# Layer-norm statistics spread over the key steps of an attention period, the ones-row fill moved to the Pool engine, and the weight-scan counter given an initial credit

A Trainium2 kernel in raw Bass, reviewed for correctness before it was run.

## The reference

~~~python
import numpy as np
import jax
import jax.numpy as jnp
def _softmax(x, axis=-1):
    return jax.nn.softmax(x, axis=axis)
def _gelu(x):
    return jax.nn.gelu(x, approximate=True)
def _silu(x):
    return jax.nn.silu(x)
def _sigmoid(x):
    return jax.nn.sigmoid(x)
def _layernorm(x, axis=-1, eps=1e-05):
    m = jnp.mean(x, axis=axis, keepdims=True)
    v = jnp.var(x, axis=axis, keepdims=True)
    return (x - m) / jnp.sqrt(v + eps)
def _scatter_add(tgt, idx, src, axis=0):
    return tgt.at[idx].add(src)
def _segment_sum(src, seg, n):
    return jax.ops.segment_sum(src, seg, n)
kernel_name = 'mk_flamingo_gated_d1_seqx_r4_d4dccf'
def setup_inputs(seed: int=0):
    np.random.seed(seed)
    _w = jnp.asarray
    def _rec_inputs():
        import jax
        import jax.numpy as jnp
        _rk = jax.random.key(seed)
        x = 7.22e-05 + 1 * jax.random.normal(jax.random.fold_in(_rk, 1), (4, 512, 512), jnp.float32)
        _lenS = 512 - jax.random.randint(jax.random.fold_in(_rk, 7), (4,), 0, max(1, 512 // 4) + 1, jnp.int32)
        _lenS2 = 1601 - jax.random.randint(jax.random.fold_in(_rk, 8), (4,), 0, max(1, 1601 // 4) + 1, jnp.int32)
        _ctx_2048P = jax.random.normal(jax.random.fold_in(_rk, 11), (4, 16, 512), jnp.float32)
        _ctx_2048c = jax.random.dirichlet(jax.random.fold_in(_rk, 511), 0.3 * jnp.ones((16,), jnp.float32), (4, 1601))
        _ctx_2048t = jnp.einsum('bsk,bkd->bsd', _ctx_2048c, _ctx_2048P)
        _ctx_2048t = _ctx_2048t * jax.lax.rsqrt(jnp.mean(jnp.square(_ctx_2048t)) + 1e-12) * 0.953939
        ctx_2048 = 4.13588e-05 + 0.999923 * (_ctx_2048t + 0.3 * jax.random.normal(jax.random.fold_in(_rk, 611), (4, 1601, 512), jnp.float32))
        _g = jax.random.normal(jax.random.fold_in(_rk, 9001), (2, 1), jnp.float32)
        _g = jnp.sign(_g) * jnp.maximum(jnp.abs(_g), 1.0) + (_g == 0) * 1.0
        g_xattn = _g[0]
        g_ffn = _g[1]
        return (x, ctx_2048, g_xattn, g_ffn)
    x, ctx_2048, g_xattn, g_ffn = _rec_inputs()
    def _L0_xattn_setup():
        import math
        import jax, jax.numpy as jnp
        import numpy as np
        HEADS = 16
        MASKED_BIAS = -10000.0
        def _mha(q, k, v):
            B, Sq, D = q.shape
            Sk = k.shape[-2]
            hd = D // HEADS
            qh = q.reshape(B, Sq, HEADS, hd).transpose(0, 2, 1, 3)
            kh = k.reshape(B, Sk, HEADS, hd).transpose(0, 2, 1, 3)
            vh = v.reshape(B, Sk, HEADS, hd).transpose(0, 2, 1, 3)
            scores = jnp.einsum('bhqd,bhkd->bhqk', qh, kh) / math.sqrt(hd)
            qi = jnp.arange(Sq)[:, None] + (Sk - Sq)
            ki = jnp.arange(Sk)[None, :]
            causal = ki <= qi
            scores = jnp.where(causal[None, None], scores, jnp.asarray(MASKED_BIAS, scores.dtype))
            attn = jax.nn.softmax(scores, axis=-1)
            out = jnp.einsum('bhqk,bhkd->bhqd', attn, vh)
            return out.transpose(0, 2, 1, 3).reshape(B, Sq, D)
        key = jax.random.key(seed)
        kq, kk, kv = jax.random.split(key, 3)
        B, S, D = (4, 256, 512)
        q = jax.random.normal(kq, (B, S, D), dtype=jnp.float32)
        k = jax.random.normal(kk, (B, S, D), dtype=jnp.float32)
        v = jax.random.normal(kv, (B, S, D), dtype=jnp.float32)
        return {'q': q, 'k': k, 'v': v}
    _L0_xattn_all = _L0_xattn_setup()
    _L0_xattn_in = {k: v for k, v in _L0_xattn_all.items() if k in ()}
    del _L0_xattn_all
    def _L0_ffn_setup():
        import jax, jax.numpy as jnp
        import numpy as np
        def _sparsify_2to4(h):
            B, S, I = h.shape
            g = h.reshape(B, S, I // 4, 4)
            a = jnp.abs(g)
            _, idx = jax.lax.top_k(a, 2)
            pos = jnp.arange(4)
            mask = (pos == idx[..., 0:1]) | (pos == idx[..., 1:2])
            return (g * mask.astype(g.dtype)).reshape(B, S, I)
        key = jax.random.key(seed)
        k1, k2, k3, k4 = jax.random.split(key, 4)
        B, S, H, I = (4, 512, 512, 2048)
        x = jax.random.normal(k1, (B, S, H), dtype=jnp.float32)
        w_gate = jax.random.normal(k2, (H, I), dtype=jnp.float32) / np.sqrt(H)
        w_up = jax.random.normal(k3, (H, I), dtype=jnp.float32) / np.sqrt(H)
        w_down = jax.random.normal(k4, (I, H), dtype=jnp.float32) / np.sqrt(I)
        return {'x': x, 'w_gate': w_gate, 'w_up': w_up, 'w_down': w_down}
    _L0_ffn_all = _L0_ffn_setup()
    _L0_ffn_in = {k: v for k, v in _L0_ffn_all.items() if k in ('w_gate', 'w_up', 'w_down')}
    del _L0_ffn_all
    return {'x': x, 'ctx_2048': ctx_2048, 'g_xattn': g_xattn, 'g_ffn': g_ffn, 'L0_ffn_w_gate': _L0_ffn_in['w_gate'], 'L0_ffn_w_up': _L0_ffn_in['w_up'], 'L0_ffn_w_down': _L0_ffn_in['w_down']}
def reference(x, ctx_2048, g_xattn, g_ffn, L0_ffn_w_gate, L0_ffn_w_up, L0_ffn_w_down):
    import jax
    import jax.numpy as jnp
    def _L0_xattn_ref(q, k, v):
        import math
        import jax, jax.numpy as jnp
        import numpy as np
        HEADS = 16
        MASKED_BIAS = -10000.0
        def _mha(q, k, v):
            B, Sq, D = q.shape
            Sk = k.shape[-2]
            hd = D // HEADS
            qh = q.reshape(B, Sq, HEADS, hd).transpose(0, 2, 1, 3)
            kh = k.reshape(B, Sk, HEADS, hd).transpose(0, 2, 1, 3)
            vh = v.reshape(B, Sk, HEADS, hd).transpose(0, 2, 1, 3)
            scores = jnp.einsum('bhqd,bhkd->bhqk', qh, kh) / math.sqrt(hd)
            qi = jnp.arange(Sq)[:, None] + (Sk - Sq)
            ki = jnp.arange(Sk)[None, :]
            causal = ki <= qi
            scores = jnp.where(causal[None, None], scores, jnp.asarray(MASKED_BIAS, scores.dtype))
            attn = jax.nn.softmax(scores, axis=-1)
            out = jnp.einsum('bhqk,bhkd->bhqd', attn, vh)
            return out.transpose(0, 2, 1, 3).reshape(B, Sq, D)
        return _mha(q, k, v)
    def _L0_ffn_ref(x, w_gate, w_up, w_down):
        import jax, jax.numpy as jnp
        import numpy as np
        def _sparsify_2to4(h):
            B, S, I = h.shape
            g = h.reshape(B, S, I // 4, 4)
            a = jnp.abs(g)
            _, idx = jax.lax.top_k(a, 2)
            pos = jnp.arange(4)
            mask = (pos == idx[..., 0:1]) | (pos == idx[..., 1:2])
            return (g * mask.astype(g.dtype)).reshape(B, S, I)
        h = jax.nn.silu(jnp.einsum('bsh,hi->bsi', x, w_gate)) * jnp.einsum('bsh,hi->bsi', x, w_up)
        h_sparse = _sparsify_2to4(h)
        return jnp.einsum('bsi,ih->bsh', h_sparse, w_down)
    x = x + jnp.tanh(g_xattn[0]) * _L0_xattn_ref(_layernorm(x, axis=-1), ctx_2048, ctx_2048)
    x = x + jnp.tanh(g_ffn[0]) * _L0_ffn_ref(_layernorm(x, axis=-1), L0_ffn_w_gate, L0_ffn_w_up, L0_ffn_w_down)
    return x
_drawn_inputs = setup_inputs
def setup_inputs(seed=0):
    import zlib
    import numpy as np
    out = dict(_drawn_inputs(seed))
    spreads = {}
    factors = {}
    for name, (base, spread) in spreads.items():
        noise = np.random.default_rng([zlib.crc32(name.encode()), seed]).standard_normal(out[name].shape)
        drawn = base * np.exp(spread * noise) if base else spread * noise
        out[name] = jnp.asarray(drawn.astype(out[name].dtype))
    for name, factor in factors.items():
        out[name] = (out[name] * factor).astype(out[name].dtype)
    return out
~~~

## The kernel before

This version passed the check below.

Parts that the change does not touch are left out, as marked.

~~~python
from contextlib import ExitStack
import concourse.bass as bass
from concourse import mybir
F32 = mybir.dt.float32
F32R = mybir.dt.float32r
BF16 = mybir.dt.bfloat16
F16 = mybir.dt.float16
U32 = mybir.dt.uint32
ALU = mybir.AluOpType
ACT = mybir.ActivationFunctionType
AX = mybir.AxisListType
P = 128
HEADS = 16
HD = 32
EPS = 1e-5
MASKED = -1e30
S_BANKS = 2
M_BANKS = 3
P_RING = 8
def gated_cross_attention_ffn(nc, x, ctx_kv, g_xattn, g_ffn, w_gate, w_up, w_down, out):
    B, SQ, D = x.shape
    SK = ctx_kv.shape[1]
    INNER = w_gate.shape[1]
    QT = SQ // P
    HG = P // HD
    G = D // P
    UNITS = B * G
    KT = -(-SK // P)
    KLAST = SK - (KT - 1) * P
    SHIFT = SK - SQ
    SKP = SK + SK % 2
    SCALE = float(HD) ** -0.5
    VW = HD + 1
# ... lines 34 to 37 left out
    MASKW = P + 2
# ... lines 39 to 52 left out
    CHUNKS = [(t, a, w) for t in range(QT) for a, w in max_chunks(t)]
    NCH = len(CHUNKS)
    PER_T = [len(max_chunks(t)) for t in range(QT)]
    EXPS = 2 * KT
    GROUPS = -(-KT // 4)
    TG = GROUPS + 1
    STACK_DMAS = 2 * 3 * 2
    SCAN = G * INNER // 8
# ... lines 61 to 63 left out
    with ExitStack() as outer:
        def sem(name):
            return outer.enter_context(nc.semaphore(name))
        def keep(name, shape, dt=F32):
            return outer.enter_context(nc.sbuf_tensor(name, shape, dt))
        x_sb = keep("x_sb", [P, UNITS, QT, P])
        ident = keep("ident", [P, P])
        gates = keep("gates", [P, 2])
        tanhs = keep("tanhs", [P, 2])
        stats = keep("stats", [P, QT, 6])
        mv = keep("mv", [P, QT, 2])
        var = keep("var", [P, QT])
        root = keep("root", [P, QT])
        tmp_s = keep("tmp_s", [P, QT])
        mean = keep("mean", [P, B, QT])
        rstd = keep("rstd", [P, B, QT])
        w_raw = keep("w_raw", [P, 3, SCAN])
        inv_scale = keep("inv_scale", [P, 3])
        w_scale = keep("w_scale", [P, 3])
        w_loaded = [sem(f"w_loaded{i}") for i in range(3)]
        ln_chain = sem("ln_chain")
        rstd_ready = sem("rstd_ready")
        gates_loaded = sem("gates_loaded")
        tanh_ready = sem("tanh_ready")
        x_loaded = [sem("x_loaded_first"), sem("x_loaded_rest")]
        sp_passed = sem("sp_passed")
        pool_passed = sem("pool_passed")
        dve_passed = sem("dve_passed")
        NORM_LINKS = 14
        def norm_stats(dve, turn, b):
            done = [NORM_LINKS * turn]
            v, y, t = (w[:, :] for w in (var, root, tmp_s))
            def link(ins):
                ins.then_inc(ln_chain, 1)
                done[0] += 1
                dve.wait_ge(ln_chain, done[0])
            for n in range(QT):
                xs = x_sb[:, :, n, :].rearrange("p (b g) d -> p b g d", b=B)[:, b]
                last = dve.bn_stats(stats[:, n, :], xs)
            link(last)
            dve.sem_inc(dve_passed, 1)
            for n in range(QT):
                last = dve.bn_aggr(mv[:, n, :], stats[:, n, :])
            link(last)
            dve.tensor_copy(mean[:, b, :], mv[:, :, 0])
            link(dve.tensor_scalar(v, mv[:, :, 1], EPS, None, ALU.add))
            link(dve.reciprocal(t, v))
            link(dve.tensor_scalar(t.bitcast(U32), t.bitcast(U32), 1, None, ALU.logical_shift_right))
            link(dve.tensor_scalar(y, t, 0.97 * 2.0 ** 63.5, None, ALU.mult))
            for step in range(3):
                link(dve.tensor_tensor(t, y, y, ALU.mult))
                link(dve.scalar_tensor_tensor(t, t, -0.5, v, ALU.mult, ALU.mult))
                if step < 2:
                    link(dve.scalar_tensor_tensor(y, t, 1.5, y, ALU.add, ALU.mult))
            dve.scalar_tensor_tensor(rstd[:, b, :], t, 1.5, y, ALU.add, ALU.mult).then_inc(rstd_ready, 1)
        JB = INNER // SQ
        M = 4
        PIECES = 6 * JB
        ORDER = [(0, 0), (0, 1), *((j - k // 2, k) for j in range(1, JB) for k in range(3)), (JB - 1, 2)]
        w_rest = sem("w_rest")
        def load_piece(sp, q):
            j, kind, half = *ORDER[q // 2], q % 2
            if q >= 3:
                sp.wait_ge(w_rest, q - 2)
            dst = w_raw[:, q % 3, :].rearrange("p (a n) -> p a n", a=2)
            if kind < 2:
                w = (w_gate, w_up)[kind].rearrange("(c p) n -> p c n", p=P)
                src = w[:, 2 * half:2 * half + 2, SQ * j:SQ * j + SQ]
            else:
                src = w_down[SQ * j:SQ * j + SQ, :].rearrange("(p m) d -> p m d", m=M)[:, 2 * half:2 * half + 2, :]
            sp.dma_start(dst, src).then_inc(w_loaded[q % 3], 16)
        with ExitStack() as ctx:
            def sb(name, shape, dt=F32):
                return ctx.enter_context(nc.sbuf_tensor(name, shape, dt))
            def pb(name, shape, dt=F32):
                return ctx.enter_context(nc.psum_tensor(name, shape, dt))
# ... lines 140 to 144 left out
            qT_lo = sb("qT_lo", [P, SQ], F32R)
            k_stack = sb("k_stack", [3 * HD + 1, 4 * 2, SKP], F32R)
            q_stack = sb("q_stack", [3 * HD + 1, 4 * 2, SQ], F32R)
            xq = sb("xq", [P, 2, QT, P])
# ... lines 149 to 197 left out
            LOOPS = UNITS // 2 - 1
# ... lines 199 to 206 left out
            CUTS = [0, 2, 4, 5, 8, 11, 14, 17, 19, 21, 23, 24, 25, 26]
# ... lines 208 to 213 left out
            START_BANKS = [ps_t, ps_m, ps_s[0], ps_s[1], ps_t]
            START_CHUNKS = {14: 0, 17: 1, 20: 2, 22: 3, 24: 4}
            def turn_bank(v, i):
                return START_BANKS[i] if isinstance(v, int) and v < 2 else ps_t
            def max_reads_before(p, i):
                n = 2 * NCH
                last = i - M_BANKS if i >= M_BANKS else (n - 1 - (n - 1 - i) % M_BANKS) - n
                return n * p + last + 1 + M_BANKS
            TURN_STEPS = {0: {8: 0, 10: 1, 12: 2}, 1: {1: 3, 3: 4}}
            def join_step(p):
                return 7 if isinstance(p, int) and p == 0 else 0
            def row_steps(p):
                return (9, 10) if isinstance(p, int) and p == 0 else (4, 5)
            @block.sync
            def _(sp):
                for i, g in enumerate((g_xattn, g_ffn)):
                    sp.dma_start(gates[:, i:i + 1], g.rearrange("(a n) -> a n", a=1).partition_broadcast(P)
                                 ).then_inc(gates_loaded, 16)
                def load_kv(b, g, par):
                    src = ctx_v[b, g]
                    sp.dma_start(kv_sb[:, par, 0:KT - 1, :],
                                 src[0:(KT - 1) * P, :].rearrange("(t p) d -> p t d", p=P)
                                 ).then_inc(kv_loaded[par], 16)
                    sp.dma_start(kv_sb[0:KLAST, par, KT - 1, :], src[(KT - 1) * P:SK, :]
                                 ).then_inc(kv_loaded[par], 16)
                def load_x(b):
                    for g in range(G):
                        sp.dma_start(x_sb[:, b * G + g, :, :], x_v[:, b, g]).then_inc(x_loaded[min(b, 1)], 16)
                def scan_weights(n):
                    if not (isinstance(n, int) and n == 0):
                        sp.wait_ge(scan_read, 3 * n)
                        sp.sem_inc(sp_passed, 1)
                    for i, w in enumerate((w_gate, w_up, w_down)):
                        src = w.rearrange("a n -> (a n)").rearrange("(p n k) -> n p k", p=P, k=SCAN)
                        sp.dma_start(w_raw[:, i, :], src[n]).then_inc(scan_loaded, 16)
                def fill_stacks(v, par, r):
                    if not (isinstance(v, int) and v < 2):
                        sp.wait_ge(s_ready, EXPS * (2 * (v - 2) + r + 1))
                    for done, stack, parts in ((TG - 1, k_stack, (kT_hi, kT_hi, kT_lo)),
                                               (TG, q_stack, (qT_hi, qT_lo, qT_hi))):
                        sp.wait_ge(lo_ready, TG * v + done)
                        for j in (2 * r, 2 * r + 1):
                            for n, part in enumerate(parts):
                                sp.dma_start(stack[HD * n:HD * n + HD, 4 * par + j, :].bitcast(F32),
                                             part[HD * j:HD * j + HD, :].bitcast(F32)
                                             ).then_inc(stack_loaded[2 * par + r], 16)
                def free_kv(v):
                    sp.wait_ge(t_ready, TG * v + GROUPS)
                    sp.sem_inc(sp_passed, 1)
                    sp.wait_ge(v_ready, 2 * (v + 1))
                    sp.sem_inc(sp_passed, 1)
                load_kv(0, 0, 0)
                load_x(0)
# ... lines 267 to 273 left out
                fill_stacks(1, 1, 0)
                def period(it, c, more, left):
                    par, r = c // 2, c % 2
                    u = 2 * it + par
                    if r == 0 and (more or c == 0):
                        fill_stacks(u + 1, 1 - par, 1)
                    if c == 1:
                        scan_weights(it)
                    if r == 1 and more:
                        free_kv(u + 1)
                        if c == 1:
                            load_kv((it + 1) // 2, 2 * ((it + 1) % 2) + 1, 1)
                        else:
                            load_kv(((it + 2) // 2) % B, 2 * ((it + 2) % 2), 0)
                        fill_stacks(u + 2, par, 0)
                all_periods(sp, period)
                sp.wait_ge(scan_read, 24)
                for q in range(3):
                    load_piece(sp, q)
                sp.wait_ge(kv_loaded[0], 32 * (UNITS // 2 + 1))
            @block.gpsimd
            def _(pool):
                pool.memset(ident[:, :], 0.0)
                pool.memset(ident_b[:, :], 0.0)
                pool.memset(kT_hi[:, SK:SKP].bitcast(F32), 0.0)
                pool.memset(kT_lo[:, SK:SKP].bitcast(F32), 0.0)
                pool.memset(mask_k[:, :], 0.0)
                pool.memset(mask_q[:, :], 0.0).then_inc(consts_zero, 1)
                pool.wait_ge(consts_zero, 1)
                for m in (ident, ident_b):
                    pool.affine_select(out=m[:, :], in_=m[:, :], compare_op=ALU.not_equal, fill=1.0,
                                       base=0, pattern=[[-1, P]], channel_multiplier=1)
                pool.affine_select(out=mask_k[:, :], in_=mask_k[:, :], compare_op=ALU.is_gt, fill=MASKED,
                                   base=0, pattern=[[1, MASKW]], channel_multiplier=-1)
                pool.affine_select(out=mask_q[:, :], in_=mask_q[:, :], compare_op=ALU.is_gt, fill=MASKED,
                                   base=0, pattern=[[-1, P]], channel_multiplier=1).then_inc(consts_ready, 1)
                pool.memset(v_ones[:, :, :, :, :], 1.0)
                pool.memset(oT[:, :, :], 0.0).then_inc(consts_zero, 1)
                def copy_v(v, loads, par):
                    pool.wait_ge(kv_loaded[par], 32 * loads)
                    if not (isinstance(v, int) and v < 2):
                        pool.wait_ge(pv_done, 2 * EXPS * (v - 1) + P_RING)
                    pool.sem_inc(pool_passed, 1)
                    pool.tensor_copy(v_ones[:, par, 0:KT - 1, :, 0:HD],
                                     kv_sb[:, par, 0:KT - 1, :].rearrange("p t (h d) -> p t h d", h=HG)
                                     ).then_inc(v_ready, 1)
                    pool.tensor_copy(v_ones[0:KLAST, par, KT - 1, :, 0:HD],
                                     kv_sb[0:KLAST, par, KT - 1, :].rearrange("p (h d) -> p h d", h=HG)
                                     ).then_inc(v_ready, 1)
                pool.wait_ge(consts_zero, 2)
                copy_v(0, 1, 0)
                def period(it, c, more, left):
                    par = c // 2
                    if c == 0 or (c == 2 and more):
                        copy_v(2 * it + par + 1, it + 1 + par, 1 - par)
                all_periods(pool, period)
                pool.wait_ge(amax_ready, 1)
                pool.partition_all_reduce(amax_all[:, :], amax[:, :], P, bass.bass_isa.ReduceOp.max
                                          ).then_inc(amax_shared, 1)
            @block.scalar
            def _(act):
                act.sem_inc(exp_done, S_BANKS)
                act.sem_inc(o_copied, 1)
                act.wait_ge(gates_loaded, 32)
                act.activation(tanhs[:, :], gates[:, :], ACT.Tanh).then_inc(tanh_ready, 1)
                def round_hi(v, i):
                    act.wait_ge(t_ready, TG * v + i + 1)
                    if i < GROUPS:
                        w = min(512, SK - 512 * i)
                        act.activation(kT_hi[:, 512 * i:512 * i + w], turn_bank(v, i)[:, 0:w], ACT.Copy).then_inc(hi_ready, 1)
                    else:
                        act.activation(qT_hi[:, :], turn_bank(v, i)[:, :], ACT.Copy).then_inc(hi_ready, 1)
                def copy_row(p, c, hh):
                    act.wait_ge(row_ready, 2 * p + hh + 1)
                    act.activation(q_stack[3 * HD:3 * HD + 1, 2 * c + hh, :], ps_m[3 * HD:3 * HD + 1, :],
                                   ACT.Copy).then_inc(row_copied, 1)
                def copy_o(p, c):
# ... lines 351 to 359 left out
                for hh in range(2):
                    copy_row(0, 0, hh)
                def period(it, c, more, left):
                    p = 4 * it + c
                    u = 2 * it + c // 2
                    for kt in range(KT):
                        K, w = key_rows(kt), SQ - q_start(kt)
# ... lines 367 to 372 left out
                        if kt == 0:
                            if not (isinstance(p, int) and p == 0):
                                copy_o(p - 1, (c + 3) % 4)
                        if more and kt in TURN_STEPS[c % 2]:
                            if TURN_STEPS[c % 2][kt] == 0:
                                for r in range(2):
                                    act.wait_ge(stack_loaded[2 * (1 - c // 2) + r],
                                                16 * STACK_DMAS * (it + 1 + c // 2))
                            round_hi(u + 2, TURN_STEPS[c % 2][kt])
                        if left and kt in row_steps(p):
                            copy_row(p + 1, (c + 1) % 4, row_steps(p).index(kt))
                all_periods(act, period)
                copy_o(4 * LOOPS + 3, 3)
            @block.vector
            def _(dve):
                dve.sem_inc(max_read, M_BANKS)
                dve.memset(ps_o[:, :], 0.0)
                dve.memset(k_stack[3 * HD:3 * HD + 1, :, :].bitcast(F32), 1.0).then_inc(ones_row, 1)
                def unit_norms(turn, b):
                    dve.wait_ge(rstd_ready, turn + 1)
                    for dst, src in ((mean_u, mean), (rstd_u, rstd)):
                        dve.tensor_copy(
                            dst[:, :, :].rearrange("p (b g) t -> p b g t", b=B)[:, b],
                            src[:, b, :].unsqueeze(1).to_broadcast([P, G, QT])
                            ).then_inc(unit_stats, 1)
                def norm_q(v, par, tiles):
                    for t in tiles:
                        last = dve.tensor_scalar(xq[:, par, t, :], x_sb[:, v, t, :], mean_u[:, v, t:t + 1],
                                                 rstd_u[:, v, t:t + 1], ALU.subtract, ALU.mult)
                    if QT - 1 in tiles:
                        last.then_inc(xq_ready, 1)
                def rest_lo(v, i):
                    dve.wait_ge(hi_ready, TG * v + i + 1)
                    if i < GROUPS:
                        s = slice(512 * i, min(SK, 512 * i + 512))
                        dve.tensor_tensor(kT_lo[:, s], turn_bank(v, i)[:, 0:s.stop - s.start], kT_hi[:, s].bitcast(F32),
                                          ALU.subtract).then_inc(lo_ready, 1)
                    else:
                        dve.tensor_tensor(qT_lo[:, :], turn_bank(v, i)[:, :], qT_hi[:, :].bitcast(F32),
                                          ALU.subtract).then_inc(lo_ready, 1)
# ... lines 413 to 426 left out
                def add_attention(p, c, u):
                    o = ps_m[:, :].rearrange("p (t w) -> p t w", t=QT)
                    dve.wait_ge(ot_ready, p + 3)
                    dve.reciprocal(den_inv[:, :, :], o[:, :, HD:HD + 65:64]).then_inc(tail_chain, 1)
                    dve.wait_ge(tail_chain, 2 * p + 1)
                    for hh in range(2):
                        last = dve.scalar_tensor_tensor(
                            att[:, :, hh, :], o[:, :, 64 * hh:64 * hh + HD], tanhs[:, 0:1],
                            den_inv[:, :, hh:hh + 1].to_broadcast([P, QT, HD]), ALU.mult, ALU.mult)
                    last.then_inc(tail_chain, 1)
                    dve.wait_ge(tail_chain, 2 * p + 2)
                    xs = x_sb[:, u, :, 64 * (c % 2):64 * (c % 2) + 64]
                    dve.tensor_tensor(xs, xs, att[:, :, :, :].rearrange("p t h d -> p t (h d)"),
                                      ALU.add).then_inc(x_added, 1)
                for i in range(GROUPS):
                    rest_lo(0, i)
                dve.wait_ge(x_loaded[0], 16 * G)
                norm_stats(dve, 0, 0)
                unit_norms(0, 0)
                dve.wait_ge(unit_stats, 2)
                norm_q(0, 0, range(QT))
                rest_lo(0, GROUPS)
                for i in range(2 * NCH):
                    read_max(0, 0, i)
                    if i < QT:
                        norm_q(1, 1, (i,))
                    if i in START_CHUNKS:
                        rest_lo(1, START_CHUNKS[i])
                join_max(0, 0)
                dve.wait_ge(tanh_ready, 1)
                NORM_STEPS = [4, 6, 7, 9]
                def read_scan(n, i):
                    dve.wait_ge(scan_loaded, 48 * (n + 1))
                    dve.tensor_reduce(amax_part[:, i, n, :], w_raw[:, i, :], AX.X, ALU.max,
                                      apply_absolute_value=True).then_inc(scan_read, 1)
                def join_scans():
                    dve.wait_ge(scan_read, 24)
                    dve.tensor_reduce(amax[:, :], amax_part[:, :, :, 0], AX.X, ALU.max).then_inc(amax_ready, 1)
                def weight_scales():
                    dve.wait_ge(amax_shared, 1)
                    dve.tensor_scalar(amax[:, :], amax_all[:, :], 1e-30, None, ALU.max).then_inc(scale_chain, 1)
                    dve.wait_ge(scale_chain, 1)
                    dve.tensor_scalar(pow2[:, :].bitcast(U32), amax[:, :].bitcast(U32), 0x7F800000, None,
                                      ALU.bitwise_and).then_inc(scale_chain, 1)
                    dve.wait_ge(scale_chain, 2)
                    dve.tensor_scalar(inv_scale[:, :], pow2[:, :], 2.0 ** -14, None, ALU.mult
                                      ).then_inc(scale_chain, 1)
                    dve.wait_ge(scale_chain, 3)
                    dve.reciprocal(w_scale[:, :], inv_scale[:, :]).then_inc(scale_chain, 1)
                def period(it, c, more, left):
                    p = 4 * it + c
                    u = 2 * it + c // 2
                    if c == 2 and not more:
                        join_scans()
                    if c == 3 and not more:
                        weight_scales()
                        norm_stats(dve, LOOPS + 1, B - 2)
                    for kt in range(KT):
                        if left and kt == join_step(p):
                            join_max(p + 1, (c + 1) % 4)
                        for chunk in chunks_at(p, c, kt, left):
                            read_max(*chunk)
                        if kt == 2:
                            prev = 2 * it - 1 if c == 0 else 2 * it + (c - 1) // 2
                            if not (isinstance(p, int) and p == 0):
                                add_attention(p - 1, (c + 3) % 4, prev)
                        if more and kt in TURN_STEPS[c % 2]:
                            rest_lo(u + 2, TURN_STEPS[c % 2][kt])
                        if c % 2 == 0 and more and kt in NORM_STEPS:
                            if kt == NORM_STEPS[0]:
                                dve.wait_ge(unit_stats, 2 * ((it + 1) // 2 + 1) if not isinstance(it, int) else 2)
                            norm_q((u + 2) % UNITS, c // 2, (NORM_STEPS.index(kt),))
                        if c == 1 and kt in (6, 8, 10):
                            read_scan(it, (6, 8, 10).index(kt))
                        if c == 3 and more and kt == 8:
                            dve.wait_ge(x_loaded[1], 16 * G * (B - 1))
                            norm_stats(dve, it + 1, (it + 1) % B)
                            unit_norms(it + 1, (it + 1) % B)
                all_periods(dve, period)
                add_attention(4 * LOOPS + 3, 3, 2 * LOOPS + 1)
            @block.tensor
            def _(pe):
                pe.sem_inc(pv_done, P_RING)
                pe.sem_inc(ot_ready, 2)
                pe.wait_ge(consts_ready, 1)
                pe.wait_ge(ones_row, 1)
                def turn(v, loads, par, i):
                    bank = turn_bank(v, i)
                    if not (isinstance(v, int) and v < 2):
                        pe.wait_ge(lo_ready, TG * v + i)
                    elif i == TG - 1 or v == 1:
                        pe.wait_ge(lo_ready, TG * v + 1 if i == TG - 1 else TG)
                    if i < GROUPS:
                        pe.wait_ge(kv_loaded[par], 32 * loads)
                        for t in range(4 * i, min(KT, 4 * i + 4)):
                            K = key_rows(t)
                            last = pe.transpose(bank[:, P * (t % 4):P * (t % 4) + K], kv_sb[0:K, par, t, :],
                                                ident[0:K, 0:K])
                    else:
                        pe.wait_ge(xq_ready, v + 1)
                        for t in range(QT):
                            last = pe.transpose(bank[:, P * t:P * t + P], xq[:, par, t, :], ident[:, :])
                    last.then_inc(t_ready, 1)
                def score_max(p, c, i):
# ... lines 531 to 534 left out
                    masked = n + 1 == NCH or CHUNKS[n + 1][0] != t
                    last = pe.matmul(bank[:, 0:w], q_stack[0:3 * HD, 2 * c + hh, P * t:P * t + P],
                                     k_stack[0:3 * HD, 2 * c + hh, a:a + w], start=True, stop=True)
                    if masked:
                        last = pe.matmul(bank[:, w - P:w], ident_b[:, :], mask_q[:, :], start=False, stop=True,
# ... lines 540 to 547 left out
                def score(p, c, kt, hh, left):
# ... lines 549 to 551 left out
                    if left == 2 or (left == 1 and e < 4):
                        pe.wait_ge(exp_done, EXPS * p + e + 1)
                        if left == 1 and e == 2:
                            pe.wait_ge(max_read, 8 * NCH * (LOOPS + 1) + M_BANKS)
                    else:
                        pe.wait_ge(exp_done, EXPS * p + e - 1)
# ... lines 558 to 564 left out
                    last.then_inc(s_ready, 1)
                def values(p, c, kt, hh, unit=None):
                    K, q0, e = key_rows(kt), q_start(kt), 2 * kt + hh
                    pe.wait_ge(exp_done, EXPS * p + e + 1 + S_BANKS)
# ... lines 569 to 579 left out
                                            ident[0:64 + VW, 0:64 + VW])
                    last.then_inc(ot_ready, 1)
                for i in range(TG):
                    turn(0, 1, 0, i)
                pe.wait_ge(stack_loaded[0], 16 * STACK_DMAS)
                for i in range(2 * NCH):
                    score_max(0, 0, i)
                    if i in START_CHUNKS:
                        turn(1, 1, 1, START_CHUNKS[i])
                pe.wait_ge(lo_ready, 2 * TG)
                max_row(0, 0, 0)
                pe.wait_ge(row_copied, 1)
                max_row(0, 0, 1)
                def period(it, c, more, left):
                    p = 4 * it + c
                    u = 2 * it + c // 2
                    first = isinstance(p, int) and p == 0
                    if left == 2:
                        if first:
                            pe.wait_ge(stack_loaded[1], 16 * STACK_DMAS)
                        else:
                            pe.wait_ge(stack_loaded[(c + 2) % 4], 16 * STACK_DMAS * (it + 1 + c // 2))
                    for kt in range(KT):
                        chunks = chunks_at(p, c, kt, left)
# ... lines 604 to 611 left out
                        score(p, c, kt, 1, left)
                        if more and kt in TURN_STEPS[c % 2]:
                            turn(u + 2, it + 2, c // 2, TURN_STEPS[c % 2][kt])
                        if kt == 2 and not first:
                            turn_o(p - 1, (c + 3) % 4)
# ... lines 617 to 638 left out
        with ExitStack() as ctx:
            def sb(name, shape, dt=F32):
                return ctx.enter_context(nc.sbuf_tensor(name, shape, dt))
            def pb(name, shape, dt=F32):
                return ctx.enter_context(nc.psum_tensor(name, shape, dt))
            IT = JB * M
            X_SCALE = 256.0
            HID_SCALE = 2.0 ** -50
# ... lines 647 to 706 left out
            XT_BANKS = [ps_g[0], ps_u[0], ps_g[1], ps_u[1]]
            @block.sync
            def _(sp):
                for q in range(3, PIECES):
                    load_piece(sp, q)
                def store(b):
                    for t in range(QT):
                        sp.wait_ge(y_ready, QT * b + t + 1)
                        sp.sem_inc(sp_passed, 1)
                        xv = x_sb[:, :, t, :].rearrange("p (b g) d -> p b g d", b=B)
                        sp.dma_start(out_v[b, t].rearrange("p (g d) -> p g d", g=G), xv[:, b]).then_inc(y_stored, 16)
                with sp.Fori(0, B) as b:
                    store(b)
                sp.wait_ge(y_stored, 16 * B * QT)
            @block.scalar
            def _(act):
# ... lines 723 to 762 left out
            def _(dve):
                def norm_tokens(b, tiles):
                    if 0 in tiles and not is_batch(b, 0):
                        dve.wait_ge(xt_turned, G * b)
                    for t in tiles:
                        dve.tensor_scalar(xn[:, t, :, :],
                                          x_sb[:, :, t, :].rearrange("p (b g) d -> p b g d", b=B)[:, b],
                                          mean[:, b, t:t + 1], rstd[:, b, t:t + 1], ALU.subtract, ALU.mult).then_inc(xn_ready, 1)
                def turned_lo(b):
                    for c in range(G):
                        dve.wait_ge(xt_hi_ready, G * b + c + 1)
                        dve.scalar_tensor_tensor(xT_lo[:, c, :], XT_BANKS[c][:, :], X_SCALE, xT_hi[:, c, :],
                                                 ALU.mult, ALU.subtract).then_inc(xt_lo_ready, 1)
                def split(q):
                    kind, hi, lo = weights_of(q)
# ... lines 778 to 808 left out
                def add_down(b, tiles):
                    for t in tiles:
                        dve.wait_ge(down_ready, QT * b + t + 1)
                        xv = x_sb[:, :, t, :].rearrange("p (b g) d -> p b g d", b=B)[:, b]
                        dve.scalar_tensor_tensor(xv, ps_d[t][:, :].rearrange("p (g d) -> p g d", g=G),
                                                 out_scale[:, 0:1], xv, ALU.mult, ALU.add).then_inc(y_ready, 1)
                def batch(b):
                    first = is_batch(b, 0)
# ... lines 817 to 823 left out
                    for i in range(IT):
# ... lines 825 to 827 left out
                        dve.scalar_tensor_tensor(silu[:, s, :], silu[:, s, :], 1.0, ps_g[s][:, :],
                                                 ALU.add, ALU.mult).then_inc(silu_ready, 1)
                        dve.wait_ge(silu_ready, n + 1)
                        dve.wait_ge(up_ready, n + 1)
                        if not (first and i < 2):
                            dve.wait_ge(hid_lo_ready, n - 1)
                        dve.scalar_tensor_tensor(hid[:, s, :], silu[:, s, :], HID_SCALE, ps_u[s][:, :],
                                                 ALU.mult, ALU.mult).then_inc(hid_ready, 1)
                        dve.wait_ge(hid_hi_ready, n + 1)
                        dve.tensor_tensor(hid_lo[:, i % M, :], hid[:, s, :], hid_hi[:, i % M, :],
                                          ALU.subtract).then_inc(hid_lo_ready, 1)
                        if first:
                            for q in pieces_after(i):
                                split(q)
                        if first and i == STATS_TILE:
                            norm_stats(dve, LOOPS + 2, B - 1)
                        if not first and i in ADD_TILES:
                            add_down(b - 1, ADD_TILES[i])
                        if not is_batch(b, B - 1) and i in NORM_TILES:
                            norm_tokens(b + 1, NORM_TILES[i])
                        if i == IT - 1 and not is_batch(b, B - 1):
                            turned_lo(b + 1)
                        if i % M == M - 1:
                            select(JB * b + i // M)
                STATS_TILE = 10
                ADD_TILES = {2: (0, 1), 4: (2,), 5: (3,)}
                NORM_TILES = {12: (0, 1), 13: (2, 3)}
                dve.tensor_scalar(tanh_scale[:, :], inv_scale[:, 0:1], 0.5 / X_SCALE, None, ALU.mult
                                  ).then_inc(factors, 1)
                dve.tensor_scalar(out_scale[:, :], inv_scale[:, 0:1], inv_scale[:, 1:2],
                                  0.5 / (X_SCALE * X_SCALE * HID_SCALE), ALU.mult, ALU.mult).then_inc(factors, 1)
                dve.wait_ge(factors, 2)
                dve.tensor_scalar(out_scale[:, :], out_scale[:, :], inv_scale[:, 2:3], tanhs[:, 1:2],
                                  ALU.mult, ALU.mult).then_inc(factors, 1)
                dve.wait_ge(factors, 3)
                all_batches(dve, batch)
                add_down(B - 1, range(QT))
            @block.tensor
            def _(pe):
                def down(b, j, behind=None):
                    k = JB * b + j
                    pe.wait_ge(kept_ready, k + 1)
# ... lines 870 to 886 left out
                def turn_x(b):
                    pe.wait_ge(xn_ready, QT * (b + 1))
                    for c in range(G):
                        if not is_batch(b, 0):
                            pe.wait_ge(hid_ready if c % 2 else silu_ready, IT * b - 1 + c // 2)
                        for t in range(QT):
                            last = pe.transpose(XT_BANKS[c][:, P * t:P * t + P], xn[:, t, c, :], ident[:, :])
                        last.then_inc(xt_turned, 1)
                def batch(b):
# ... lines 896 to 899 left out
                    for i in range(IT):
# ... lines 901 to 903 left out
                        if first and m == 0:
                            pe.wait_ge(w_rest, 6 * j + 2 - (2 if j else 0))
                        for w_hi, w_lo, bank, read, ready in ((wg_hi, wg_lo, ps_g[s], silu_ready, gate_ready),
                                                              (wu_hi, wu_lo, ps_u[s], hid_ready, up_ready)):
                            if not (first and i < 2):
                                pe.wait_ge(read, n - 1)
                            if first and m == 0 and bank is ps_u[0]:
                                pe.wait_ge(w_rest, 6 * j + 4 - (2 if j else 0))
                            cols = slice(SQ * j + m, SQ * j + SQ, M)
                            for c in range(G):
# ... lines 914 to 927 left out
_INS = ["x", "ctx_2048", "g_xattn", "g_ffn", "L0_ffn_w_gate", "L0_ffn_w_up", "L0_ffn_w_down"]
def kernel(**inputs):
# ... lines 930 to 935 left out
    for name in _INS:
        a = _np.ascontiguousarray(inputs[name])
        arrays[f"in_{name}_dram"] = a
        args.append(nc.dram_tensor(f"in_{name}_dram", a.shape, _mybir.dt.from_np(a.dtype), kind="ExternalInput").ap())
    shape = _np.asarray(inputs["x"]).shape
    y = nc.dram_tensor("out_0_dram", shape, _mybir.dt.float32, kind="ExternalOutput").ap()
# ... lines 942 to 945 left out
~~~

## The change

The layer-norm statistics for the next batch were one long burst on the vector engine at a single key step of every fourth period. The change cuts them into `NORM_PARTS` pieces, one per key step, so that the maximum reads and rounding remainders in the same queue are not held up. The fill of the ones row of `k_stack` goes to Pool, and the tensor engine waits for it only before the first work that needs it. `scan_read` starts with a credit of 3, and its waits are raised by the same amount.

~~~diff
--- before.py
+++ after.py
@@ -88,35 +88,39 @@
         x_loaded = [sem("x_loaded_first"), sem("x_loaded_rest")]
         sp_passed = sem("sp_passed")
         pool_passed = sem("pool_passed")
         dve_passed = sem("dve_passed")
-        NORM_LINKS = 14
-        def norm_stats(dve, turn, b):
-            done = [NORM_LINKS * turn]
+        NORM_PARTS = QT + 4
+        NORM_LINKS = [0] * QT + [1, 6, 9, 12, 14]
+        def norm_part(dve, turn, b, i):
+            done = [NORM_LINKS[-1] * turn + NORM_LINKS[i]]
             v, y, t = (w[:, :] for w in (var, root, tmp_s))
             def link(ins):
                 ins.then_inc(ln_chain, 1)
                 done[0] += 1
                 dve.wait_ge(ln_chain, done[0])
-            for n in range(QT):
-                xs = x_sb[:, :, n, :].rearrange("p (b g) d -> p b g d", b=B)[:, b]
-                last = dve.bn_stats(stats[:, n, :], xs)
-            link(last)
-            dve.sem_inc(dve_passed, 1)
-            for n in range(QT):
-                last = dve.bn_aggr(mv[:, n, :], stats[:, n, :])
-            link(last)
-            dve.tensor_copy(mean[:, b, :], mv[:, :, 0])
-            link(dve.tensor_scalar(v, mv[:, :, 1], EPS, None, ALU.add))
-            link(dve.reciprocal(t, v))
-            link(dve.tensor_scalar(t.bitcast(U32), t.bitcast(U32), 1, None, ALU.logical_shift_right))
-            link(dve.tensor_scalar(y, t, 0.97 * 2.0 ** 63.5, None, ALU.mult))
-            for step in range(3):
+            if i < QT:
+                xs = x_sb[:, :, i, :].rearrange("p (b g) d -> p b g d", b=B)[:, b]
+                last = dve.bn_stats(stats[:, i, :], xs)
+                if i == QT - 1:
+                    link(last)
+                    dve.sem_inc(dve_passed, 1)
+            elif i == QT:
+                for n in range(QT):
+                    last = dve.bn_aggr(mv[:, n, :], stats[:, n, :])
+                link(last)
+                dve.tensor_copy(mean[:, b, :], mv[:, :, 0])
+                link(dve.tensor_scalar(v, mv[:, :, 1], EPS, None, ALU.add))
+                link(dve.reciprocal(t, v))
+                link(dve.tensor_scalar(t.bitcast(U32), t.bitcast(U32), 1, None, ALU.logical_shift_right))
+                link(dve.tensor_scalar(y, t, 0.97 * 2.0 ** 63.5, None, ALU.mult))
+            else:
                 link(dve.tensor_tensor(t, y, y, ALU.mult))
                 link(dve.scalar_tensor_tensor(t, t, -0.5, v, ALU.mult, ALU.mult))
-                if step < 2:
+                if i < NORM_PARTS - 1:
                     link(dve.scalar_tensor_tensor(y, t, 1.5, y, ALU.add, ALU.mult))
-            dve.scalar_tensor_tensor(rstd[:, b, :], t, 1.5, y, ALU.add, ALU.mult).then_inc(rstd_ready, 1)
+                else:
+                    dve.scalar_tensor_tensor(rstd[:, b, :], t, 1.5, y, ALU.add, ALU.mult).then_inc(rstd_ready, 1)
         JB = INNER // SQ
         M = 4
         PIECES = 6 * JB
         ORDER = [(0, 0), (0, 1), *((j - k // 2, k) for j in range(1, JB) for k in range(3)), (JB - 1, 2)]
@@ -240,9 +244,9 @@
                     for g in range(G):
                         sp.dma_start(x_sb[:, b * G + g, :, :], x_v[:, b, g]).then_inc(x_loaded[min(b, 1)], 16)
                 def scan_weights(n):
                     if not (isinstance(n, int) and n == 0):
-                        sp.wait_ge(scan_read, 3 * n)
+                        sp.wait_ge(scan_read, 3 * n + 3)
                         sp.sem_inc(sp_passed, 1)
                     for i, w in enumerate((w_gate, w_up, w_down)):
                         src = w.rearrange("a n -> (a n)").rearrange("(p n k) -> n p k", p=P, k=SCAN)
                         sp.dma_start(w_raw[:, i, :], src[n]).then_inc(scan_loaded, 16)
@@ -286,9 +290,9 @@
                         else:
                             load_kv(((it + 2) // 2) % B, 2 * ((it + 2) % 2), 0)
                         fill_stacks(u + 2, par, 0)
                 all_periods(sp, period)
-                sp.wait_ge(scan_read, 24)
+                sp.wait_ge(scan_read, 24 + 3)
                 for q in range(3):
                     load_piece(sp, q)
                 sp.wait_ge(kv_loaded[0], 32 * (UNITS // 2 + 1))
             @block.gpsimd
@@ -320,8 +324,9 @@
                     pool.tensor_copy(v_ones[0:KLAST, par, KT - 1, :, 0:HD],
                                      kv_sb[0:KLAST, par, KT - 1, :].rearrange("p (h d) -> p h d", h=HG)
                                      ).then_inc(v_ready, 1)
                 pool.wait_ge(consts_zero, 2)
+                pool.memset(k_stack[3 * HD:3 * HD + 1, :, :].bitcast(F32), 1.0).then_inc(ones_row, 1)
                 copy_v(0, 1, 0)
                 def period(it, c, more, left):
                     par = c // 2
                     if c == 0 or (c == 2 and more):
@@ -386,9 +391,9 @@
             @block.vector
             def _(dve):
                 dve.sem_inc(max_read, M_BANKS)
                 dve.memset(ps_o[:, :], 0.0)
-                dve.memset(k_stack[3 * HD:3 * HD + 1, :, :].bitcast(F32), 1.0).then_inc(ones_row, 1)
+                dve.sem_inc(scan_read, 3)
                 def unit_norms(turn, b):
                     dve.wait_ge(rstd_ready, turn + 1)
                     for dst, src in ((mean_u, mean), (rstd_u, rstd)):
                         dve.tensor_copy(
@@ -440,9 +445,10 @@
                                       ALU.add).then_inc(x_added, 1)
                 for i in range(GROUPS):
                     rest_lo(0, i)
                 dve.wait_ge(x_loaded[0], 16 * G)
-                norm_stats(dve, 0, 0)
+                for i in range(NORM_PARTS):
+                    norm_part(dve, 0, 0, i)
                 unit_norms(0, 0)
                 dve.wait_ge(unit_stats, 2)
                 norm_q(0, 0, range(QT))
                 rest_lo(0, GROUPS)
@@ -459,9 +465,9 @@
                     dve.wait_ge(scan_loaded, 48 * (n + 1))
                     dve.tensor_reduce(amax_part[:, i, n, :], w_raw[:, i, :], AX.X, ALU.max,
                                       apply_absolute_value=True).then_inc(scan_read, 1)
                 def join_scans():
-                    dve.wait_ge(scan_read, 24)
+                    dve.wait_ge(scan_read, 24 + 3)
                     dve.tensor_reduce(amax[:, :], amax_part[:, :, :, 0], AX.X, ALU.max).then_inc(amax_ready, 1)
                 def weight_scales():
                     dve.wait_ge(amax_shared, 1)
                     dve.tensor_scalar(amax[:, :], amax_all[:, :], 1e-30, None, ALU.max).then_inc(scale_chain, 1)
@@ -479,9 +485,10 @@
                     if c == 2 and not more:
                         join_scans()
                     if c == 3 and not more:
                         weight_scales()
-                        norm_stats(dve, LOOPS + 1, B - 2)
+                        for i in range(NORM_PARTS):
+                            norm_part(dve, LOOPS + 1, B - 2, i)
                     for kt in range(KT):
                         if left and kt == join_step(p):
                             join_max(p + 1, (c + 1) % 4)
                         for chunk in chunks_at(p, c, kt, left):
@@ -497,20 +504,20 @@
                                 dve.wait_ge(unit_stats, 2 * ((it + 1) // 2 + 1) if not isinstance(it, int) else 2)
                             norm_q((u + 2) % UNITS, c // 2, (NORM_STEPS.index(kt),))
                         if c == 1 and kt in (6, 8, 10):
                             read_scan(it, (6, 8, 10).index(kt))
-                        if c == 3 and more and kt == 8:
+                        if c == 3 and more and 0 <= kt - 3 < NORM_PARTS:
                             dve.wait_ge(x_loaded[1], 16 * G * (B - 1))
-                            norm_stats(dve, it + 1, (it + 1) % B)
+                            norm_part(dve, it + 1, (it + 1) % B, kt - 3)
+                        if c == 3 and more and kt == 3 + NORM_PARTS:
                             unit_norms(it + 1, (it + 1) % B)
                 all_periods(dve, period)
                 add_attention(4 * LOOPS + 3, 3, 2 * LOOPS + 1)
             @block.tensor
             def _(pe):
                 pe.sem_inc(pv_done, P_RING)
                 pe.sem_inc(ot_ready, 2)
                 pe.wait_ge(consts_ready, 1)
-                pe.wait_ge(ones_row, 1)
                 def turn(v, loads, par, i):
                     bank = turn_bank(v, i)
                     if not (isinstance(v, int) and v < 2):
                         pe.wait_ge(lo_ready, TG * v + i)
@@ -585,8 +592,9 @@
                 for i in range(2 * NCH):
                     score_max(0, 0, i)
                     if i in START_CHUNKS:
                         turn(1, 1, 1, START_CHUNKS[i])
+                pe.wait_ge(ones_row, 1)
                 pe.wait_ge(lo_ready, 2 * TG)
                 max_row(0, 0, 0)
                 pe.wait_ge(row_copied, 1)
                 max_row(0, 0, 1)
@@ -839,9 +847,10 @@
                         if first:
                             for q in pieces_after(i):
                                 split(q)
                         if first and i == STATS_TILE:
-                            norm_stats(dve, LOOPS + 2, B - 1)
+                            for part in range(NORM_PARTS):
+                                norm_part(dve, LOOPS + 2, B - 1, part)
                         if not first and i in ADD_TILES:
                             add_down(b - 1, ADD_TILES[i])
                         if not is_batch(b, B - 1) and i in NORM_TILES:
                             norm_tokens(b + 1, NORM_TILES[i])
~~~

## The check

The check is the build for the chip, then a run in the instruction-level simulator with its race detector on. The run must end, and the outputs must be finite and agree with the reference within bounds. The ways it can end:

A. it passes
B. a data race: two accesses to the same memory (SBUF, PSUM or DRAM) that nothing orders, a PSUM bank conflict among them
C. a semaphore race: a wait that different increments can meet, or an increment or clear that is not ordered with a wait and can change what the wait sees
D. deadlock or hang: instructions wait on each other for ever, whether the build finds the cycle, the simulator stops, or the run times out
E. NaN or inf turns up in an output or on the way
F. wrong values: finite, but they differ from the reference by more than the check allows
G. a read of memory that was never written or still holds another tile's data, or an access out of bounds
H. the build refuses the kernel: no space, an operand or instruction that the hardware rules do not allow, or a check of the builder such as low-precision accumulation
I. the chip stops the program with an error

## The review, before the run

Sizes used: QT = 4, KT = 13, G = 4, B = 4, UNITS = 16, LOOPS = 7, TG = 5, NORM_PARTS = 8.

**`ln_chain` counts.** Safe. The offsets are `[0,0,0,0,1,6,9,12,14]`. Part 3 links once, part 4 five times, parts 5 and 6 three times each, part 7 twice, for a total of 14 as before. Each RAW on `var`, `root` and `tmp_s` inside and across the parts still has a link. `rstd_ready` still rises once per turn.

**Steps.** Safe. Parts run at kt 3 to 10 and `unit_norms` at kt 11, below KT = 13. The next `norm_q` waits on `unit_stats` in the following period.

**`scan_read`.** Safe. It gets 3 + 8·3 = 27. The waits `3 * n + 3` and `24 + 3` all moved, and reads of scan n cannot start before SP passes its wait.

**`ones_row`.** Safe. Pool writes row 96 only; the stack DMAs write rows 0–95 and `score_max` reads `0:3 * HD`. PE waits before `max_row` and before any score.

**`ps_o` memset.** PE no longer learns of it through `ones_row`. However, `pe.wait_ge(lo_ready, 2 * TG)` is met by later vector instructions, so it is still ordered.

**`x_sb`: least trust.** Its writer in this phase is `add_attention`, at kt == 2 of each period, whose last instruction is `tensor_tensor(xs, xs, att...)` with `x_added`. The new reader is `bn_stats` of part 0, at kt == 3 of c == 3. Do they touch the same bytes?

- At c = 3 the added unit is `prev` = 2·it + 1. The batch read is (it + 1) % 4.
- it = 0..4: units 1, 3, 5, 7, 9 (batches 0, 0, 1, 1, 2) against batches 1, 2, 3, 0, 1. Disjoint.
- it = 5: unit 11, in batch 2, against batch 2. Overlap, columns 0–63.
- it = 6: unit 13, in batch 3, against batch 3. Overlap.

The values from those two turns do not matter, because turns LOOPS + 1 and LOOPS + 2 compute these batches again. The accesses still happen.

Both run on the vector engine. The Trainium skill's VectorE page says program order and the drain do not make a same-engine read-after-write safe. The kernel follows this elsewhere, for example with `ln_chain`, `tail_chain` and `unit_stats`.

No visible vector wait on `x_added` stands between the add and the read. The other candidates for an indirect order are:

- `read_max` at kt 3. If `CUTS` is indexed by kt, it holds chunks 5, 6, 7. With M_BANKS = 3 their matmuls depend on reads 2, 3, 4, all issued before the add.
- `rest_lo(u + 2, 4)` waits on `hi_ready`. That goes back through ACT to PE's `turn`, which needs `lo_ready` from `rest_lo(u + 2, 3)` at kt 1, again before the add.
- `tail_chain` 2p+2 comes before the add itself.
- `x_loaded[1]` was met long ago.

The first indirect proof is at kt 4: chunk 8's matmul waits for read 5, issued after the add. The old place, kt == 8, was therefore covered by the maximum traffic without a wait of its own. Parts 1–3 at kt 4–6 are covered too; part 0 at kt 3 is not. A wait on `x_added`, or a start at kt 4 (the last part at 11, `unit_norms` at 12), would close it.

Two things could save it. An omitted line of `read_max` might wait on its own engine, or the detector might accept vector program order. The self-waits throughout the kernel argue against the second.

**Deadlock.** The earlier `x_loaded[1]` wait needs only loads that SP appears to issue before the periods. No new cycle was found.

**Build and numerics.** The Pool memset covers one partition from 96, 8·1602 fp32 elements, through the same bitcast as before. The arithmetic is unchanged.

Chances: A 0.29, B 0.61, C 0.03, D 0.02, E 0.01, F 0.01, G 0.01, H 0.02, I 0.00.

Forecast: B.

## The result

The version failed with a data race.

~~~text
RaceCondition: Serialization hazard (Pool instruction with Q7 core 0 writing SBUF partitions 96-111 then Pool instruction with Q7 core 6 writing SBUF partitions 96-111): the earlier instruction is Pool instruction #18 and engine Pool is only synchronized with Pool instructions through #17 when the current instruction issues; two Q7 cores both reading, or both writing, the same 16 SBUF partitions at the same time can corrupt data and hang the Pool engine (seen on trn2 hardware). Make the Pool engine wait for the earlier instruction's completion before it issues the current one.
Earlier instruction:
I-368 :  PL Memset wait:S[consts_zero]>=2 out=[dt.float32@k_stack_set+1230336:[[12816, 1], [1, 12816]]] mode=Const constant=1065353216  update:S[ones_row]++1
Current instruction:
I-371 :  PL TensorCopy out=[dt.float32@v_ones_set:[[3536, 128], [34, 48], [1, 32]]] in=[dt.float32@kv_sb_set:[[3328, 128], [1, 1536]]]  update:S[v_ready]++1
~~~

## The repair

A later version passed the same check. Against the failing version:

~~~diff
--- before.py
+++ after.py
@@ -238,21 +238,20 @@
                     sp.dma_start(kv_sb[:, par, 0:KT - 1, :],
                                  src[0:(KT - 1) * P, :].rearrange("(t p) d -> p t d", p=P)
                                  ).then_inc(kv_loaded[par], 16)
                     sp.dma_start(kv_sb[0:KLAST, par, KT - 1, :], src[(KT - 1) * P:SK, :]
                                  ).then_inc(kv_loaded[par], 16)
                 def load_x(b):
                     for g in range(G):
                         sp.dma_start(x_sb[:, b * G + g, :, :], x_v[:, b, g]).then_inc(x_loaded[min(b, 1)], 16)
                 def scan_weights(n):
-                    if not (isinstance(n, int) and n == 0):
-                        sp.wait_ge(scan_read, 3 * n + 3)
-                        sp.sem_inc(sp_passed, 1)
+                    sp.wait_ge(scan_read, 3 * n + 3)
+                    sp.sem_inc(sp_passed, 1)
                     for i, w in enumerate((w_gate, w_up, w_down)):
                         src = w.rearrange("a n -> (a n)").rearrange("(p n k) -> n p k", p=P, k=SCAN)
                         sp.dma_start(w_raw[:, i, :], src[n]).then_inc(scan_loaded, 16)
                 def fill_stacks(v, par, r):
                     if not (isinstance(v, int) and v < 2):
                         sp.wait_ge(s_ready, EXPS * (2 * (v - 2) + r + 1))
                     for done, stack, parts in ((TG - 1, k_stack, (kT_hi, kT_hi, kT_lo)),
                                                (TG, q_stack, (qT_hi, qT_lo, qT_hi))):
                         sp.wait_ge(lo_ready, TG * v + done)
@@ -320,18 +319,19 @@
                     pool.sem_inc(pool_passed, 1)
                     pool.tensor_copy(v_ones[:, par, 0:KT - 1, :, 0:HD],
                                      kv_sb[:, par, 0:KT - 1, :].rearrange("p t (h d) -> p t h d", h=HG)
                                      ).then_inc(v_ready, 1)
                     pool.tensor_copy(v_ones[0:KLAST, par, KT - 1, :, 0:HD],
                                      kv_sb[0:KLAST, par, KT - 1, :].rearrange("p (h d) -> p h d", h=HG)
                                      ).then_inc(v_ready, 1)
                 pool.wait_ge(consts_zero, 2)
                 pool.memset(k_stack[3 * HD:3 * HD + 1, :, :].bitcast(F32), 1.0).then_inc(ones_row, 1)
+                pool.wait_ge(ones_row, 1)
                 copy_v(0, 1, 0)
                 def period(it, c, more, left):
                     par = c // 2
                     if c == 0 or (c == 2 and more):
                         copy_v(2 * it + par + 1, it + 1 + par, 1 - par)
                 all_periods(pool, period)
                 pool.wait_ge(amax_ready, 1)
                 pool.partition_all_reduce(amax_all[:, :], amax[:, :], P, bass.bass_isa.ReduceOp.max
                                           ).then_inc(amax_shared, 1)
@@ -500,19 +500,22 @@
                         if more and kt in TURN_STEPS[c % 2]:
                             rest_lo(u + 2, TURN_STEPS[c % 2][kt])
                         if c % 2 == 0 and more and kt in NORM_STEPS:
                             if kt == NORM_STEPS[0]:
                                 dve.wait_ge(unit_stats, 2 * ((it + 1) // 2 + 1) if not isinstance(it, int) else 2)
                             norm_q((u + 2) % UNITS, c // 2, (NORM_STEPS.index(kt),))
                         if c == 1 and kt in (6, 8, 10):
                             read_scan(it, (6, 8, 10).index(kt))
                         if c == 3 and more and 0 <= kt - 3 < NORM_PARTS:
-                            dve.wait_ge(x_loaded[1], 16 * G * (B - 1))
+                            if kt == 3:
+                                dve.wait_ge(x_loaded[1], 16 * G * (B - 1))
+                                dve.wait_ge(x_added, p)
+                                dve.sem_inc(dve_passed, 1)
                             norm_part(dve, it + 1, (it + 1) % B, kt - 3)
                         if c == 3 and more and kt == 3 + NORM_PARTS:
                             unit_norms(it + 1, (it + 1) % B)
                 all_periods(dve, period)
                 add_attention(4 * LOOPS + 3, 3, 2 * LOOPS + 1)
             @block.tensor
             def _(pe):
                 pe.sem_inc(pv_done, P_RING)
                 pe.sem_inc(ot_ready, 2)
~~~

## Which parts matter

Each of these was run through the same check:

- only the part of the repair at lines 247 to 249 (from `if not (isinstance(n, int) and n == 0):`) of the failing version: failed with a data race, as before
- only the part of the repair at lines 329 to 329 (from `copy_v(0, 1, 0)`) of the failing version: failed with a data race ("RaceCondition: Single-core race (core 0) / READ(x_sb) without proper synchronization with prior op WRITE(x_sb) which is DVE instruction #1085, but this READ is only synchronized with DVE instructions through #1084. / Prior Instruction I-2144 : DVE TensorTensor out=[dt.float32@x_sb_set:R[DVE_tmp_2151][[8192, 128], [128, 4], [1, 64]]] in=[dt.float32@x_sb_set:R[DVE_tmp_2151][[8192, 128], [128, 4], [1, 64]], dt.float32@att_set:[[256, 128], [1, 256]]] op=AluOpType.add  update:S[x_added]++1")
- only the part of the repair at lines 509 to 509 (from `dve.wait_ge(x_loaded[1], 16 * G * (B - 1))`) of the failing version: failed with a data race, as before
- the repair without its part at lines 247 to 249 (from `if not (isinstance(n, int) and n == 0):`) of the failing version: passed the check
- the repair without its part at lines 329 to 329 (from `copy_v(0, 1, 0)`) of the failing version: failed with a data race, as before
- the repair without its part at lines 509 to 509 (from `dve.wait_ge(x_loaded[1], 16 * G * (B - 1))`) of the failing version: failed with a data race ("RaceCondition: Single-core race (core 0) / READ(x_sb) without proper synchronization with prior op WRITE(x_sb) which is DVE instruction #1085, but this READ is only synchronized with DVE instructions through #1084. / Prior Instruction I-2144 : DVE TensorTensor out=[dt.float32@x_sb_set:R[DVE_tmp_2151][[8192, 128], [128, 4], [1, 64]]] in=[dt.float32@x_sb_set:R[DVE_tmp_2151][[8192, 128], [128, 4], [1, 64]], dt.float32@att_set:[[256, 128], [1, 256]]] op=AluOpType.add  update:S[x_added]++1")

## Why

There are two independent faults of one class, a data race. The Pool one stops the run first.

**Pool fault.** The change adds `pool.memset(k_stack[3 * HD:3 * HD + 1, :, :].bitcast(F32), 1.0).then_inc(ones_row, 1)` between `pool.wait_ge(consts_zero, 2)` and `copy_v(0, 1, 0)`.

The memset covers one partition, 96, and 8 × 1602 = 12816 elements. The message names "Q7 core 0 writing SBUF partitions 96-111" for it. So core 0 did the work of an instruction that starts at partition 96.

The next copy covers 128 partitions of `v_ones` from partition 0, and the message gives its partitions 96-111 to core 6. The tensors differ, but two cores write the same 16 partitions.

Nothing makes Pool wait for the memset between them. `consts_zero` at 2 orders only what stands before the memset, which fits "synchronized with Pool instructions through #17" with the memset as #18. With v = 0, `copy_v` waits only on `kv_loaded`, which DMAs raise. In the visible lines `ones_row` was waited on by PE alone. While the fill was on the vector engine, this pair did not exist.

**`x_sb` fault.** Part 0 of the statistics moved from kt 8 to kt 3, one step after `add_attention` at kt 2. The add's last instruction, `tensor_tensor(xs, xs, ...)`, raises `x_added`, and no visible line of the vector engine waits for it.

At c = 3 the added unit is 2·it + 1 and the batch read is (it + 1) % 4. The first overlap is it = 5, unit 11 in batch 2. The next is it = 6, unit 13 in batch 3.

With only the Pool wait added, the run reports READ(x_sb) against that add, DVE #1085, with synchronization through #1084. This fits the wait on `tail_chain` just before the add. The report does not print the reader. That it is `bn_stats` follows from the code and from the repair that removes it.

**The repair.**
- `pool.wait_ge(ones_row, 1)` (lines 329) makes Pool wait for the memset before the copy. It removes the first fault and, alone, uncovers the second.
- The block at lines 509 adds `dve.wait_ge(x_added, p)` at kt == 3. After `add_attention(p - 1, ...)` the count is p, if no hidden line adds to it, so this waits for exactly that add. Without this block the `x_sb` race is reported; with it alone, the check fails as before.
- The unconditional wait in `scan_weights` (lines 247 to 249) has nothing to do with either. Without it the repair passes, and alone it changes nothing. For n = 0 it waits for 3, which the initial credit supplies.

Both waits order the real accesses, so they cure the hazards and do not merely silence the check. The parts at lines 329 and 509 together are enough, since the repair without lines 247 to 249 passed.

**Not settled.** It is open whether, inside the block at lines 509, the `x_added` wait suffices without `dve.sem_inc(dve_passed, 1)` and without moving the `x_loaded` wait under `if kt == 3` (not run). The path that ordered the old read at kt 8 is not shown; the earlier version only proves that the check accepted it. Starting the parts at kt 4 instead was not run.

## On a chip

For the Pool pair, the tool message says that such overlapping writes can corrupt data and hang the Pool engine, as seen on trn2 hardware; the GPSIMD page of the Trainium skill supports the ordering half, that consecutive Pool instructions are not a barrier between cores, but its own measurement is of stale reads. For `x_sb` no harm to the output is shown: the code has turns `LOOPS + 1` and `LOOPS + 2` compute those batches again, and `rest_lo` at kt 3 stands between the add and the read, while the skill's VectorE page measured, in the cases it tried, that one intervening Vector operation removes the staleness.

## The review in hindsight

The letter was right, and the reason given is a real fault, but it is the second one. The `x_sb` analysis decided the forecast: it compared the unit added at kt 2 with the batch read at kt 3, found the overlap at it = 5 and 6, saw that no visible wait used `x_added`, and proposed the wait that the repair adds. The run with only the Pool wait confirmed it.

The first failure was passed over at "**`ones_row`.** Safe. Pool writes row 96 only". That step compared bytes of `k_stack` with DMA and PE users of `k_stack`, and did not look at the Pool queue the memset had joined. It did not ask whether two Pool instructions on different tensors can conflict.

The code gave signs. The new memset is the only Pool operand in the visible lines that does not start at partition 0, and the review itself noted where it starts ("one partition from 96"). The last wait of Pool on its own work, `consts_zero` at 2, stands before the memset, and the copy right after it waits only on DMA loads. The review quoted the rule that program order is not enough on the Vector engine, but did not ask the same of Pool. That core 0 serves an operand that starts at partition 96, and that the checker also objects to write against write in different tensors, are things only the message states.

## What to carry to other kernels

When an instruction moves to the Pool engine, check its neighbours in that queue as well as the users of its tensor. An operand that starts at a partition other than 0 can put a different Q7 core on the same 16 partitions as the next instruction, and if both read or both write them, Pool needs a wait for completion or an explicit drain between them.

When a read moves earlier in a loop, list the last writes of its buffer on the same engine and find a semaphore wait that covers each one; a place that was safe by indirect order need not be safe a few steps earlier. One reported race can hide another, so check every moved instruction and not only the first suspect.
